# A change to a kernel

A Trainium2 kernel in raw Bass. Each change is traced through the code before it is run; then its result is given, and at the end why.

## The inputs

The reference program's inputs, by name, type and shape:

~~~text
x: float32 [16, 256, 128]
ctx_768: float32 [16, 64, 96]
mask_1x1xSxS2_bk0: bool [1, 1, 256, 64]
g_xattn: float32 [4]
g_ffn: float32 [4]
L0_xattn_Wq: float32 [128, 512]
L0_xattn_Wk: float32 [96, 512]
L0_xattn_Wv: float32 [96, 512]
L0_xattn_Wo: float32 [512, 128]
L0_xattn_bo: float32 [128]
L0_ffn_gate_w: float32 [8, 128]
L0_ffn_down_w: float32 [8, 64, 128]
L0_ffn_down_b: float32 [8, 64]
L0_ffn_up_w: float32 [8, 128, 64]
L0_ffn_up_b: float32 [8, 128]
L1_xattn_wq: float32 [128, 128]
L1_xattn_bq: float32 [128]
L1_xattn_wk: float32 [96, 128]
L1_xattn_bk: float32 [128]
L1_xattn_wv: float32 [96, 128]
L1_xattn_bv: float32 [128]
L1_xattn_wo: float32 [128, 128]
L1_xattn_bo: float32 [128]
L1_ffn_router_w: float32 [128, 8]
L1_ffn_router_b: float32 [8]
L1_ffn_we_gate: float32 [8, 128, 128]
L1_ffn_we_up: float32 [8, 128, 128]
L1_ffn_we_down: float32 [8, 128, 128]
L2_xattn_Wq: float32 [128, 1024]
L2_xattn_Wk: float32 [96, 1024]
L2_xattn_Wv: float32 [96, 1024]
L2_xattn_Wo: float32 [1024, 128]
L2_xattn_bo: float32 [128]
L2_ffn_gate_w: float32 [8, 128]
L2_ffn_gate_bias: float32 [8]
L2_ffn_w1: float32 [8, 128, 128]
L2_ffn_w3: float32 [8, 128, 128]
L2_ffn_w2: float32 [8, 128, 128]
L2_ffn_sw1: float32 [256, 128]
L2_ffn_sw3: float32 [256, 128]
L2_ffn_sw2: float32 [128, 256]
L3_xattn_ln_gamma: float32 [128]
L3_xattn_ln_beta: float32 [128]
L3_xattn_Wq: float32 [128, 1024]
L3_xattn_Wkv: float32 [96, 2048]
L3_xattn_Wo: float32 [1024, 128]
L3_xattn_bo: float32 [128]
L3_ffn_clip_x: float32 [1]
L3_ffn_clip_down: float32 [1]
L3_ffn_w_gate: float32 [352, 128]
L3_ffn_w_up: float32 [352, 128]
L3_ffn_w_down: float32 [128, 352]
~~~

## The kernel

This version passes the check below. Parts that the changes do not touch are left out, as marked.

~~~python
from contextlib import ExitStack
import concourse.bass as bass
from concourse import mybir
F32 = mybir.dt.float32
BF16 = mybir.dt.bfloat16
F32R = mybir.dt.float32r
U8 = mybir.dt.uint8
I32 = mybir.dt.int32
ALU = mybir.AluOpType
ACT = mybir.ActivationFunctionType
AX = mybir.AxisListType
ds = bass.ds
P = 128
BATCHES = 16
SEQ = 256
D = 128
KEYS = 64
DC = 96
TILES = BATCHES * SEQ // P
BANK = 512
GROUPS = TILES // 4
EPS = 1e-5
EXPERTS = 8
BN = 64
OPENING_BATCH = {12: -5, 13: -4, 14: -3}
MAGIC = 12582912.0
QMAX = 127.0
NEG = -1e30
BIG = 3e38
# ... lines 30 to 43 left out
ATTN = []
for _l, (_heads, _dh, _rows) in enumerate([(8, 64, DC), (16, 8, DC + 1), (16, 64, DC), (16, 64, DC)]):
    ATTN.append(Layer(_l, _heads, _dh, _rows, ATTN[:]))
FIRST, LAST = -5, 36
DRAIN = range(TILES - 2, TILES + 3)
OPENING = (-5, -4, -3)
OPENING_EXPERT = {0: -5, 2: -4, 4: -3}
class Signals:
    def __init__(self, sem):
# ... lines 53 to 58 left out
        self.f0_loaded = sem("f0_loaded")
# ... lines 60 to 62 left out
        self.consts_made = sem("consts_made")
# ... lines 64 to 114 left out
        self.f0_logits = sem("f0_logits")
        self.f0_exp = sem("f0_exp")
        self.f0_picks_T = sem("f0_picks_T")
        self.f0_gates_T = sem("f0_gates_T")
        self.f0_idx = sem("f0_idx")
        self.f0_T_evac = sem("f0_T_evac")
        self.f0_cols = sem("f0_cols")
        self.f0_cols_evac = sem("f0_cols_evac")
        self.table_warm = sem("table_warm")
        self.wd_made = sem("wd_made")
        self.wu_made = sem("wu_made")
        self.up0_done = sem("up0_done")
        self.act0_done = sem("act0_done")
        self.down0_done = sem("down0_done")
        self.x0_done = sem("x0_done")
        self.router_done = sem("router_done")
        self.router_evac = sem("router_evac")
        self.xnT_copied = sem("xnT_copied")
        self.w2_low = sem("w2_low")
# ... lines 134 to 169 left out
def opening(step):
    for t in OPENING:
        step(t, t % 4, t // 4)
def beside(step, t, between):
    step(t, t % 4, t // 4, between)
def steps(eng, step):
    for t in range(OPENING[-1] + 1, 4):
        step(t, t % 4, t // 4)
    with eng.Fori(1, 6) as i:
        for r in range(4):
            step(4 * i + r, r, i)
    for t in range(24, LAST):
        step(t, t % 4, t // 4)
def is_tile(n):
    return not isinstance(n, int) or 0 <= n < TILES
def is_pair(n):
    return not isinstance(n, int) or 0 <= n < BATCHES // 2
def is_batch(b):
    return not isinstance(b, int) or 0 <= b < BATCHES
def done(eng, sem, n):
    if not isinstance(n, int) or n >= 0:
        eng.wait_ge(sem, n + 1)
def link(eng, sm, count):
    def step_done(ins):
        count[0] += 1
        ins.then_inc(sm, 1)
        eng.wait_ge(sm, count[0])
    return step_done
def flamingo_program(nc, io):
    with ExitStack() as ctx:
        def sb(name, shape, dt=F32):
            return ctx.enter_context(nc.sbuf_tensor(name, shape, dt))
        def ps(name, shape, dt=F32):
            return ctx.enter_context(nc.psum_tensor(name, shape, dt))
        def sem(name):
            return ctx.enter_context(nc.semaphore(name))
        S = [ps("S0", [P, 1024]), ps("S1", [P, 1024])]
        PT = ps("PT", [P, 1024])
        GV = ps("GV", [P, BANK])
        OX = ps("OX", [P, BANK])
# ... lines 210 to 213 left out
        def wT_bank(c):
            return halves(S[1 - c // 2 % 2])[c % 2]
# ... lines 216 to 220 left out
        G = arena[:, 4096:8192].rearrange("p (n c) -> p n c", n=4)
        V = arena[:, 8192:10240].rearrange("p (n c) -> p n c", n=2)
# ... lines 223 to 229 left out
        M = sb("M", [P, 16, D])
        N = sb("N", [P, 16, D])
        ctx_b = sb("ctx_b", [P, 2, KEYS])
        ident = sb("ident", [P, P])
        ident_bf = sb("ident_bf", [P, P], BF16)
        ones = sb("ones", [P, P])
# ... lines 236 to 261 left out
        xT = sb("xT", [P, 2, P])
        stats2 = sb("stats2", [P, 4, 6])
        mv2 = sb("mv2", [P, 4, 2])
        rstd2 = sb("rstd2", [P, 4, 2])
        xn2 = sb("xn2", [P, 2, D])
        nmax = sb("nmax", [P, 2, 16])
        zsum = sb("zsum", [P, 2, 16])
        zinv = sb("zinv", [P, 2, 16])
        pT = sb("pT", [P, 2, 1024])
        wd_all = sb("wd_all", [P, EXPERTS * BN])
        wd_sel = arena[:, 2048:4096].rearrange("p (b c) -> p b c", b=BATCHES)
        wu_sel = arena[:, 8192:10240].rearrange("p (b d) -> p b d", b=BATCHES)
        h0 = arena[:, 7168:8192].rearrange("p (a t) -> p a t", a=4)
        db_in = sb("db_in", [8, BN])
        upb_in = sb("upb_in", [8, D])
        gwT = sb("gwT", [P, 2, 8])
        router_w = sb("router_w", [P, 8])
        router_b = sb("router_b", [P, 8])
        gbias = sb("gbias", [P, 8])
        pooled = sb("pooled", [P, BATCHES])
        picks0 = sb("picks0", [1, BATCHES, 2], I32)
# ... lines 283 to 286 left out
        ra = sb("ra", [P, TILES, 8])
# ... lines 288 to 321 left out
        row_scale = sb("row_scale", [P, D])
        magic = sb("magic", [P, 1])
        neg_magic = sb("neg_magic", [P, 1])
        moe1_flat = moe1[:, :, :, :].rearrange("p a e n -> p (a e n)")
        xq = moe1_flat[:, 0:2048].bitcast(BF16).rearrange("p (g t) -> p g t", g=GROUPS)
        y = moe1_flat[:, 2048:3072].rearrange("p (a q d) -> p a q d", a=2, q=4)
        silu3 = moe2_flat[:, 0:1536].rearrange("p (c t) -> p c t", c=3)
        hq = moe2_flat[:, 1536:3072].bitcast(BF16).rearrange("p (a c t) -> p a c t", a=2, c=3)
        s = Signals(sem)
        stored = [s.out_stored0, s.out_stored1]
        ffn_tiles = {1: 8, 2: 10}
        k0 = {1: 0, 2: GROUPS * 8}
        x_tok = io["x"].rearrange("b (h p) d -> p (b h) d", p=P)
        out_tok = io["out"].rearrange("b (h p) d -> p (b h) d", p=P)
        block = ctx.enter_context(nc.Block())
        @block.sync
        def _(sp):
            def load(dst, src, sm):
                sp.dma_start(dst, src).then_inc(sm, 16)
# ... lines 341 to 371 left out
            load(ln_g[:, :], io["L3_xattn_ln_gamma"].rearrange("(p a) -> p a", a=1), s.small_loaded)
            load(ln_b[:, :], io["L3_xattn_ln_beta"].rearrange("(p a) -> p a", a=1), s.small_loaded)
            load(bq_in[:, :], io["L1_xattn_bq"].rearrange("(p a) -> p a", a=1), s.small_loaded)
            load(wvT1[:, :], io["L1_v_T"], s.small_loaded)
            load(router_b[:, :], io["L1_ffn_router_b"].partition_broadcast(P), s.small_loaded)
            load(gbias[:, :], io["L2_ffn_gate_bias"].partition_broadcast(P), s.small_loaded)
            load(gwT[:, :, :].rearrange("p a e -> p (a e)"), io["gates_T"], s.small_loaded)
            load(mask_in[:, :, :], io["mask_1x1xSxS2_bk0"].rearrange("a b (h p) k -> p (a b h) k", p=P), s.small_loaded)
            sp.wait_ge(s.consts2, 4)
            load(wd_all[:, :], io["L0_down_T"], s.f0_loaded)
            for n in range(2):
                load(wu_all[BN * n:BN * n + BN, :], io["L0_up_T"], s.f0_loaded)
            load(upb_in[:, :], io["L0_ffn_up_b"], s.f0_loaded)
            load(db_in[:, :], io["L0_ffn_down_b"], s.f0_loaded)
            for n, w in enumerate(("we_gate", "we_up", "we_down")):
                load(moe1[:, n, :, :], io["L1_ffn_" + w].rearrange("e d f -> d e f"), s.f1_loaded)
            load(router_w[:, :], io["L1_ffn_router_w"], s.f1_loaded)
            for n, w in enumerate(("w1", "w3", "w2")):
                load(moe2_in[:, n, 0:8, :], io["L2_ffn_" + w].rearrange("e f d -> f e d"), s.f2_loaded)
# ... lines 391 to 404 left out
        W_LOADS = [64, 128, 192, 256]
        @block.gpsimd
        def _(pool):
            pool.memset(ident[:, :], 0.0).then_inc(s.consts_made, 1)
            pool.memset(ones[:, :], 1.0).then_inc(s.consts_made, 1)
            pool.memset(neg_half[:, :], -0.5).then_inc(s.consts_made, 1)
            pool.memset(eps[:, :], EPS).then_inc(s.consts_made, 1)
            pool.memset(magic[:, :], MAGIC).then_inc(s.consts_made, 1)
            pool.memset(neg_magic[:, :], -MAGIC).then_inc(s.consts_made, 1)
            pool.memset(hmask[:, :], 1.0).then_inc(s.consts_made, 1)
            pool.memset(q_in[:, :, :, :], 0.0).then_inc(s.consts_made, 1)
            pool.iota(rev[:, :], pattern=[[-1, 8]], base=8, channel_multiplier=0,
                      allow_small_or_imprecise_dtypes=True).then_inc(s.consts_made, 1)
            pool.wait_ge(s.consts_made, 9)
            pool.affine_select(out=ident[:, :], in_=ident[:, :], compare_op=ALU.not_equal, fill=1.0, base=0,
                               pattern=[[-1, P]], channel_multiplier=1).then_inc(s.consts2, 1)
            pool.affine_select(out=hmask[:, :], in_=hmask[:, :], compare_op=ALU.is_ge, fill=0.0, base=0,
                               pattern=[[-8, 16]], channel_multiplier=1).then_inc(s.consts2, 1)
            pool.wait_ge(s.consts2, 2)
            pool.tensor_copy(ident_bf[:, :], ident[:, :]).then_inc(s.consts2, 1)
            pool.affine_select(out=hmask[:, :], in_=hmask[:, :], compare_op=ALU.is_ge, fill=0.0, base=7,
                               pattern=[[8, 16]], channel_multiplier=-1).then_inc(s.consts2, 1)
            def attention(a):
                steps_of_layer = sum(TILES * (1 if b.l != 3 else 6) for b in ATTN[:a.l])
                per = 6 if a.l == 3 else 1
                def step(t, r, i, between=None):
                    T = a.tile0 + t
                    b = 2 * i + (r + 3) // 2
                    if r % 2 == 1 and is_batch(b):
                        par = ((r + 3) // 2) % 2
                        done(pool, s.v_done, a.fill0 + a.halves * (b - 2) + a.halves - 1)
                        pool.tensor_copy(ctx_b[0:DC + 1, par, :], ctxT[0:DC + 1, ds(b * KEYS, KEYS)]).then_inc(s.ctx_b_done, 1)
                    if a.l == 0 and isinstance(t, int) and t in (25, 27):
                        pool.wait_ge(s.small_loaded, SMALL)
# ... lines 439 to 442 left out
                    if is_tile(n):
                        j = r
                        done(pool, s.mv_done, a.tile0 + n)
                        pool.tensor_tensor(rstd[:, j, 0:1], mv[:, j, 1:2], eps[:, :], ALU.add).then_inc(s.rstd_step, 1)
                        pool.wait_ge(s.rstd_step, steps_of_layer + per * n + 1)
                        if a.l != 3:
                            pool.tensor_tensor(rstd[:, j, 1:2], rstd[:, j, 0:1], neg_half[:, :], ALU.pow).then_inc(s.rstd_done, 1)
                        else:
# ... lines 451 to 455 left out
                            pool.wait_ge(s.rstd_step, steps_of_layer + per * n + 4)
                            pool.tensor_tensor(rstd[:, j, 3:4], rstd[:, j, 3:4], eps[:, :], ALU.add).then_inc(s.rstd_step, 1)
                            pool.wait_ge(s.rstd_step, steps_of_layer + per * n + 5)
                            pool.tensor_tensor(rstd[:, j, 3:4], rstd[:, j, 3:4], neg_half[:, :], ALU.pow).then_inc(s.rstd_step, 1)
# ... lines 460 to 462 left out
                    if is_tile(n):
                        done(pool, s.mv2_done, a.tile0 + n)
                        pool.tensor_tensor(rstd2[:, q, 0:1], mv2[:, q, 1:2], eps[:, :], ALU.add).then_inc(s.rstd2_step, 1)
                        pool.wait_ge(s.rstd2_step, a.tile0 + n + 1)
                        pool.tensor_tensor(rstd2[:, q, 1:2], rstd2[:, q, 0:1], neg_half[:, :], ALU.pow).then_inc(s.rstd2_done, 1)
# ... lines 468 to 487 left out
            def split(high, low, src, sm, n):
                pool.tensor_copy(high, src).then_inc(sm, 1)
                pool.wait_ge(sm, n + 1)
                pool.tensor_tensor(low, src, high.bitcast(F32), ALU.subtract).then_inc(sm, 1)
            def split_tokens(l, g, par):
                split(xh[:, par, :].rearrange("p a t -> p (a t)"), xl[:, par, :].rearrange("p a t -> p (a t)"),
                      xnT[:, ds(g * BANK, BANK)], s.x_split, 2 * (GROUPS * (l - 1) + g))
            def moe_splits(l):
                E, K0 = ffn_tiles[l], k0[l]
                pool.wait_ge(s.xnT_copied, TILES * l)
                for g in range(2):
                    split_tokens(l, g, slice(g, g + 1))
                with pool.Fori(2, GROUPS) as g:
                    pool.wait_ge(s.gu_done, E * g + (K0 - E))
                    split_tokens(l, g, ds(g % 2, 1))
            pool.wait_ge(s.consts2, 4)
            pool.wait_ge(s.ctxT_evac, 2)
            step = attention(ATTN[0])
            opening(step)
            steps(pool, step)
            pool.wait_ge(s.g_done, ATTN[1].gfill0)
            pool.wait_ge(s.attn_w_loaded, W_LOADS[1])
            pool.tensor_copy(wq1, wq_in[:, 0:P]).then_inc(s.wq1_copied, 1)
            pool.wait_ge(s.out_done, TILES)
            pool.wait_ge(s.f0_loaded, F0)
            pool.wait_ge(s.f0_idx, 1)
            picked = [pool.alloc_register(f"down_pick{n}") for n in range(4)]
            for b in range(0, BATCHES, 2):
                pool.load(picked, picks0[0:1, b:b + 2, :].rearrange("p b k -> p (b k)"))
                for n in range(4):
                    e = pool.snap(picked[n], min_val=0, max_val=EXPERTS - 1)
                    ins = pool.tensor_copy(wd_sel[:, b + n // 2, BN * (n % 2):BN * (n % 2) + BN], wd_all[:, ds(e * BN, BN)])
                    if n % 2:
                        ins.then_inc(s.wd_made, 1)
            pool.wait_ge(s.m_evac, ATTN[2].mn0)
            pool.wait_ge(s.mn_done, ATTN[2].mn0)
            step = attention(ATTN[1])
            opening(step)
            steps(pool, step)
            moe_splits(1)
            qround = link(pool, s.q_round, [0])
            pool.wait_ge(s.q_step, Q3["inverses"])
            for n in range(9):
# ... lines 531 to 543 left out
            def over_partitions(n):
                pool.wait_ge(s.amax_done, n + 1)
                pool.partition_all_reduce(gmax[:, n:n + 1], amax1[:, n:n + 1], P, bass.bass_isa.ReduceOp.max).then_inc(s.gmax_done, 1)
            over_partitions(0)
            for g in range(2, GROUPS):
# ... lines 549 to 552 left out
            def add_y(g, r):
                done(pool, s.y_mul, g)
                pool.tensor_tensor(x[:, ds(4 * g, 4), :], y[:, r, :, :], x[:, ds(4 * g, 4), :], ALU.add).then_inc(s.y_done, 1)
            for r in range(2):
                add_y(r, r)
# ... lines 558 to 561 left out
        def _(act):
# ... lines 563 to 565 left out
            def gates():
                act.wait_ge(s.gates_loaded, GATES)
                act.activation(tg[:, :], gates_in[:, :], ACT.Tanh).then_inc(s.tg_made, 1)
                act.activation(sig[:, :], clip_in[:, :], ACT.Exp, scale=-1.0).then_inc(s.sig_exp, 1)
                act.wait_ge(s.tg_made, 1)
            def prep(a, between=None):
                K = a.K
# ... lines 573 to 586 left out
            def keys1(q):
                act.wait_ge(s.kT_done, q + 1)
                act.activation(kT[:, BANK * q:BANK * q + BANK], S[0][:, BANK * q:BANK * q + BANK], ACT.Copy).then_inc(s.m_evac, 1)
            def values1(q):
                a1 = ATTN[1]
                act.wait_ge(s.mn_done, a1.mn0 + q + 1)
                by_parity = N[0:a1.K, 8 * q:8 * q + 8, :].rearrange("p (c e) d -> p e c d", e=2)
                for e in range(2):
                    ins = act.activation(by_parity[:, e, :, :], n1_banks[q][e][0:a1.K, :].rearrange("p (c d) -> p c d", d=D),
                                         ACT.Identity, scale=tg[0:a1.K, 1:2])
                ins.then_inc(s.n_evac, 1)
            def attention(a):
                routed, rt0 = a.l in (1, 2), TILES * (a.l - 1)
                def step(t, r, i, between=None):
                    if a.l == 0 and isinstance(t, int):
                        if t in (32, 33):
# ... lines 603 to 622 left out
                    if is_tile(n):
                        done(act, s.xT2_done, a.tile0 + n)
                        dst = xn2T[:, (r + 1) % 2, :] if routed else xnT[:, ds(n * P, P)]
                        act.activation(dst, OX[:, P:2 * P], ACT.Copy, accum_out=token_sum[:, ds(n, 1)] if a.l == 0 else None).then_inc(s.xT2_evac, 1)
                    if routed and is_tile(t - 4):
                        done(act, s.router_done, rt0 + t - 4)
                        act.activation(lg[:, ds(t - 4, 1), :].rearrange("p a e -> p (a e)"), OX[:, 3 * P:3 * P + 8],
                                       ACT.Copy).then_inc(s.router_evac, 1)
                    def filled(k):
# ... lines 632 to 645 left out
                        if k == 0:
                            done(act, s.out_done, a.tile0 + 2 * b - 3)
                        act.activation(V[:, ((r + 2) // 2) % 2, BANK * k:BANK * k + BANK], GV[:, :], ACT.Copy).then_inc(s.v_evac, 1)
                    if a.halves == 2:
                        filled(0)
# ... lines 651 to 657 left out
                    if a.small and is_tile(t + 3):
                        done(act, s.q1_done, t + 3)
                        done(act, s.scores_done, a.tile0 + t + 1)
                        act.activation(qT[:, (r + 3) % 2, :], GV[:, 0:P], ACT.Identity, scale=a.scale, bias=bq_scaled[:, :]).then_inc(s.q1_evac, 1)
                    if between:
                        between()
                    filled(a.halves - 1)
                    if routed and is_tile(t - 3):
                        act.wait_ge(s.xT2_evac, a.tile0 + t - 2)
                        act.activation(xnT[:, ds((t - 3) * P, P)], xn2T[:, (r + 1) % 2, :], ACT.Copy).then_inc(s.xnT_copied, 1)
                return step
            prep(ATTN[0], gates)
# ... lines 670 to 682 left out
            def gelu(b):
                done(act, s.up0_done, b)
                done(act, s.down0_done, b - 4)
                act.activation(h0[:, b % 4, :], S[b // 2 % 2][:, BANK * (b % 2):BANK * (b % 2) + SEQ], ACT.Gelu,
                               bias=w0col[:, 1, b:b + 1]).then_inc(s.act0_done, 1)
# ... lines 688 to 695 left out
                def one(k, e):
                    done(act, s.gu_done, k)
                    done(act, s.hid_done, k - 2)
                    act.activation(silu[:, e % 2, :], S[0][:, BANK * (e % 2):BANK * (e % 2) + BANK], ACT.Silu).then_inc(s.silu_done, 1)
# ... lines 700 to 712 left out
            def second_exp():
                act.wait_ge(s.route_step, ROUTE["exp1_ready"])
                act.activation(r2[:, :], r1[:, :], ACT.Exp).then_inc(s.route_exp, 1)
# ... lines 716 to 736 left out
            def gate3(g):
                act.activation(xnT[:, ds(g * BANK, BANK)], xnT[:, ds(g * BANK, BANK)], ACT.Identity,
                               scale=sx[:, 1:2], bias=magic[:, :]).then_inc(s.x_scaled, 1)
            def integers_x(g):
                if isinstance(g, int) and g < 2:
                    act.wait_ge(s.x01_clamped, g + 1)
                else:
                    done(act, s.xq_clamped, g - 2)
                act.activation(xq[:, ds(g, 1), :].rearrange("p a t -> p (a t)"), xnT[:, ds(g * BANK, BANK)], ACT.Identity,
                               bias=neg_magic[:, :]).then_inc(s.xq_made, 1)
            def silu_of(g, c):
                done(act, s.gu3_done, 3 * g + c)
                done(act, s.h3_done, 3 * (g - 1) + c)
                src = S[0][:, BANK * c:BANK * c + BANK] if c < 2 else PT[:, 0:BANK]
                act.activation(silu3[:, c, :], src, ACT.Silu, scale=gscale[:, c:c + 1]).then_inc(s.silu3_done, 1)
            def group3(g):
                for c in range(3):
                    silu_of(g, c)
                if not isinstance(g, int) or g + 3 < GROUPS:
                    gate3(g + 3)
                if not isinstance(g, int) or g + 2 < GROUPS:
                    integers_x(g + 2)
# ... lines 759 to 768 left out
            def scale_h2(g):
                hv = hid3[:, 2, g * BANK:(g + 1) * BANK]
                act.activation(hv, hv, ACT.Identity, scale=sx[:, 3:4], bias=magic[:, :]).then_inc(s.h2_scaled, 1)
            def integers_h(g):
                done(act, s.h_scaled, g)
                done(act, s.h2_scaled, g)
                done(act, s.down3_done, g - 2)
                act.activation(hq[:, g % 2, :, :], hid3[:, :, g * BANK:(g + 1) * BANK], ACT.Identity, bias=neg_magic[:, :]).then_inc(s.hq_made, 1)
# ... lines 777 to 783 left out
        def _(dve):
            dve.memset(ctxT[DC:P, :], 1.0).then_inc(s.ctx_ones, 1)
            def prep(a):
                if a.l:
                    dve.wait_ge(s.add_row_made, 2 * a.l)
                dve.tensor_scalar(add_row[:, :], bo_in[:, a.l, :], tg[:, a.l:a.l + 1], 1.0 if a.small else 1.0 / a.H, ALU.mult, ALU.mult).then_inc(s.add_row_made, 1)
                dve.wait_ge(s.add_row_made, 2 * a.l + 1)
                row = N[DC:DC + 1, 0:a.H, :]
                bias = add_row[DC:DC + 1, :].unsqueeze(1).to_broadcast([1, a.H, D])
                if a.small:
                    dve.wait_ge(s.n_evac, a.mn0 + a.H // 8)
                    dve.tensor_tensor(row[:, 0, :], row[:, 0, :], add_row[DC:DC + 1, :], ALU.add).then_inc(s.add_row_made, 1)
                else:
                    dve.tensor_copy(row, bias).then_inc(s.add_row_made, 1)
            def attention(a):
                H = a.H
                W = H * KEYS
                def tokens(n):
                    return x[:, ds(n, 1), :].rearrange("p a d -> p (a d)")
                def step(t, r, i, between=None):
                    if is_tile(t - 1):
                        T, xt = a.tile0 + t - 1, tokens(t - 1)
                        dve.wait_ge(s.out_done, T + 1)
                        if a.l == 3:
                            dve.scalar_tensor_tensor(out=xt, in0=OX[:, 2 * P:3 * P], scalar=mask_row[:, (r + 1) % 2:(r + 1) % 2 + 1], in1=xt,
                                                     op0=ALU.add, op1=ALU.add).then_inc(s.x_done, 1)
                        else:
                            dve.tensor_tensor(xt, OX[:, 2 * P:3 * P], xt, ALU.add).then_inc(s.x_done, 1)
                    if is_tile(t + 4):
                        dve.bn_stats(stats[:, r, :], tokens(t + 4)).then_inc(s.stats_done, 1)
# ... lines 814 to 821 left out
                    if a.l == 3 and is_tile(t - 3):
                        dve.wait_ge(s.xn2_done, a.tile0 + t - 2)
                        dve.tensor_reduce(amax_x[:, ds(t - 3, 1)], xn2[:, (r + 1) % 2, :], AX.X, ALU.max,
                                          apply_absolute_value=True).then_inc(s.amax_x_done, 1)
                    if is_tile(t - 1):
                        dve.bn_stats(stats2[:, (r + 3) % 4, :], xt).then_inc(s.stats2_done, 1)
# ... lines 828 to 832 left out
                    if is_tile(n):
                        T, p, j = a.tile0 + n, r % 2, (r + 2) % 4
                        sc = S[p][:, 0:W].rearrange("p (h k) -> p h k", h=H)
                        dve.wait_ge(s.scores_done, T + 1)
                        dve.tensor_reduce(nmax[:, p, 0:H], sc, AX.X, ALU.max, negate=True).then_inc(s.max_done, 1)
                    if is_tile(t + 4):
                        dve.bn_aggr(mv[:, r, :], stats[:, r, :]).then_inc(s.mv_done, 1)
                    if is_tile(t - 1):
                        dve.bn_aggr(mv2[:, (r + 3) % 4, :], stats2[:, (r + 3) % 4, :]).then_inc(s.mv2_done, 1)
                    if is_tile(n):
                        dve.wait_ge(s.max_done, T + 1)
                        done(dve, s.turned, a.half0 + a.halves * (n - 4) + a.halves - 1)
                        dve.tensor_tensor(probs[:, j, 0:W].rearrange("p (h k) -> p h k", h=H), sc,
                                          nmax[:, p, 0:H].unsqueeze(2).to_broadcast([P, H, KEYS]), ALU.add).then_inc(s.sub_done, 1)
                    n = t + 1
                    if is_tile(n):
                        T, p, j = a.tile0 + n, (r + 1) % 2, (r + 1) % 4
                        dve.wait_ge(s.exp_done, T + 1)
                        dve.tensor_reduce(zsum[:, p, 0:H], probs[:, j, 0:W].rearrange("p (h k) -> p h k", h=H), AX.X,
                                          ALU.add).then_inc(s.sum_done, 1)
                        dve.wait_ge(s.sum_done, T + 1)
                        done(dve, s.probs_done, T - 2)
# ... lines 855 to 858 left out
                    if is_tile(n):
                        T = a.tile0 + n
# ... lines 861 to 881 left out
            def at(name):
                assert ROUTE[name] == route_count[0], (name, route_count[0])
# ... lines 884 to 889 left out
            dve.wait_ge(s.small_loaded, SMALL)
            dve.tensor_scalar(bq_scaled[:, :], bq_in[:, :], ATTN[1].scale, None, ALU.mult).then_inc(s.bq_made, 1)
            mstep = link(dve, s.mask_made, [0])
            mstep(dve.tensor_copy(mask_f[:, :, :], mask_in[:, :, :]))
# ... lines 894 to 909 left out
            at("exp0_ready")
            route(dve.scalar_tensor_tensor(out=A0, in0=E0, scalar=0.0, in1=rv, op0=ALU.is_equal, op1=ALU.mult))
            route(dve.tensor_reduce(T12[:, 0:1], A0, AX.X, ALU.max))
            route(dve.tensor_scalar(one, A0, T12[:, 0:1], None, ALU.is_equal))
            route(dve.scalar_tensor_tensor(out=B0, in0=one, scalar=-BIG, in1=E0, op0=ALU.mult, op1=ALU.add))
            route(dve.tensor_reduce(second, B0, AX.X, ALU.max))
            at("second0_ready")
            route(dve.scalar_tensor_tensor(out=A0, in0=B0, scalar=second, in1=rv, op0=ALU.is_equal, op1=ALU.mult))
            route(dve.tensor_reduce(T12[:, 1:2], A0, AX.X, ALU.max))
            at("picked0")
            route(dve.tensor_scalar(two, A0, T12[:, 1:2], None, ALU.is_equal))
            dve.wait_ge(s.f0_exp, 2)
            route(dve.scalar_tensor_tensor(out=total, in0=total, scalar=1e-8, in1=e2, op0=ALU.mult, op1=ALU.add))
            route(dve.tensor_scalar(total, total, 1.0, None, ALU.add))
            route(dve.reciprocal(first, total))
            route(dve.tensor_scalar(W12[:, 0:1], first, tg[0:16, 4:5], None, ALU.mult))
            route(dve.tensor_tensor(W12[:, 1:2], W12[:, 0:1], e2, ALU.mult))
            route(dve.tensor_scalar(Z0, one, W12[:, 0:1], None, ALU.mult))
            route(dve.scalar_tensor_tensor(out=Z0, in0=two, scalar=W12[:, 1:2], in1=Z0, op0=ALU.mult, op1=ALU.add))
            for k in range(2):
                route(dve.tensor_scalar(ra[0:16, 2 * k:2 * k + 2, :].rearrange("p a e -> p (a e)"), ident[0:16, 0:16], W12[:, k:k + 1], None, ALU.mult))
            at("gates0")
            dve.wait_ge(s.f0_picks_T, 1)
            dve.tensor_scalar(picks0[:, :, :].rearrange("p b k -> p k b"), GV[0:1, 0:32].rearrange("p (k b) -> p k b", k=2), -1.0, 8.0, ALU.mult, ALU.add).then_inc(s.f0_idx, 1)
            dve.wait_ge(s.f0_loaded, F0)
            dve.wait_ge(s.f0_idx, 1)
            dve.wait_ge(s.f0_cols_evac, 1)
            picked = [dve.alloc_register(f"up_pick{n}") for n in range(4)]
            def up_weights(b):
                if b % 2 == 0:
                    dve.load(picked, picks0[0:1, b:b + 2, :].rearrange("p b k -> p (b k)"))
                for k in range(2):
                    rows = slice(BN * k, BN * k + BN)
                    e = dve.snap(picked[2 * (b % 2) + k], min_val=0, max_val=EXPERTS - 1)
                    ins = dve.tensor_scalar(wu_sel[rows, b, :], wu_all[rows, ds(e * D, D)], w0col[rows, 0, b:b + 1], None, ALU.mult)
                ins.then_inc(s.wu_made, 1)
            def add0(b):
                done(dve, s.down0_done, b)
                xb = x[:, 2 * b:2 * b + 2, :].rearrange("p t d -> p (t d)")
                dve.tensor_tensor(xb, PT[:, BANK * (b % 2):BANK * (b % 2) + SEQ], xb, ALU.add).then_inc(s.x0_done, 1)
            for b in range(3):
                up_weights(b)
            prep(ATTN[1])
            step1 = attention(ATTN[1])
            for b in range(BATCHES):
                def batch():
                    if b + 3 < BATCHES:
                        up_weights(b + 3)
                    add0(b)
# ... lines 959 to 961 left out
                else:
                    batch()
            dve.wait_ge(s.x0_done, BATCHES)
            steps(dve, step1)
            def bct(v):
                return v.unsqueeze(2).to_broadcast([P, TILES, 8])
# ... lines 968 to 988 left out
                def product(k, e):
                    done(dve, s.silu_done, k)
                    done(dve, s.down_done, k - 2)
                    dve.tensor_tensor(hid[:, e % 2, :], S[1][:, BANK * (e % 2):BANK * (e % 2) + BANK], silu[:, e % 2, :],
                                      ALU.mult).then_inc(s.hid_done, 1)
                def gather(k, g, e):
                    done(dve, s.down_done, k)
                    done(dve, s.acc_done, k - 1)
                    for q in range(4):
                        xt = x[:, ds(4 * g + q, 1), :].rearrange("p a d -> p (a d)")
                        ins = dve.scalar_tensor_tensor(
                            out=xt, in0=PT[:, BANK * (e % 2) + P * q:BANK * (e % 2) + P * q + P],
                            scalar=gate[:, ds(4 * g + q, 1), e:e + 1].rearrange("p a b -> p (a b)"), in1=xt,
                            op0=ALU.mult, op1=ALU.add)
                    ins.then_inc(s.acc_done, 1)
# ... lines 1004 to 1016 left out
                    def product_gather():
                        if e + 1 < E:
                            product(K0 + E * g + e + 1, e + 1)
                        gather(K0 + E * g + e, g, e)
# ... lines 1021 to 1074 left out
            def clamp(g):
                xg = xnT[:, g * BANK:(g + 1) * BANK]
                done(dve, s.x_scaled, g)
                dve.tensor_scalar(xg, xg, MAGIC + QMAX, MAGIC - QMAX - 1.0, ALU.min, ALU.max).then_inc(s.x01_clamped, 1)
            def product(g, c):
                done(dve, s.silu3_done, 3 * g + c)
                src = S[1][:, BANK * c:BANK * c + BANK] if c < 2 else PT[:, BANK:2 * BANK]
                dve.scalar_tensor_tensor(out=hid3[:, c, ds(g * BANK, BANK)], in0=src, scalar=gscale[:, 3 + c:4 + c],
                                         in1=silu3[:, c, :], op0=ALU.mult, op1=ALU.mult).then_inc(s.h3_done, 1)
            def maximum(g):
                done(dve, s.h3_done, 3 * g + 2)
                dve.tensor_reduce(amax[:, ds(g, 1)], hid3[:, :, ds(g * BANK, BANK)], AX.XY, ALU.max, apply_absolute_value=True).then_inc(s.q3_step, 1)
# ... lines 1087 to 1105 left out
            def scale_h(g):
                hv = hid3[:, 0:2, g * BANK:(g + 1) * BANK]
                dve.tensor_scalar(hv, hv, sx[:, 3:4], MAGIC, ALU.mult, ALU.add).then_inc(s.h_scaled, 1)
            def clamp_h(g):
                hv = hq[:, g % 2, :, :]
                done(dve, s.hq_made, g)
                dve.tensor_scalar(hv, hv, QMAX, -QMAX - 1.0, ALU.min, ALU.max).then_inc(s.h_clamped, 1)
            def scale_y(g):
                r = g % 2
                done(dve, s.down3_done, g)
                done(dve, s.y_done, g - 2)
                dve.tensor_tensor(y[:, r, :, :], PT[:, BANK * r:BANK * r + BANK].rearrange("p (t d) -> p t d", d=D),
                                  row_scale[:, :].unsqueeze(1).to_broadcast([P, 4, D]), ALU.mult).then_inc(s.y_mul, 1)
# ... lines 1119 to 1127 left out
        def _(pe):
            def mm(out, lhsT, rhs, start=True, stop=True):
                return pe.matmul(out, lhsT, rhs, start=start, stop=stop)
            def keep_busy(count, bank):
                for _ in range(count):
                    mm(bank[:, 0:P], ones[:, :], ones[:, :])
# ... lines 1134 to 1142 left out
            def prep(a):
                K = a.K
# ... lines 1145 to 1174 left out
            def keys1():
                K = DC + 1
                pe.wait_ge(s.attn_w_loaded, W_LOADS[1])
                for q in range(2):
                    mm(S[0][:, BANK * q:BANK * q + BANK], wk_in[0:K, 0:P], ctxT[0:K, BANK * q:BANK * q + BANK]).then_inc(s.kT_done, 1)
            def values1(q):
                K = DC + 1
                pe.wait_ge(s.kvm_made, q + 1)
                if q == 1:
                    pe.wait_ge(s.m_evac, ATTN[1].mn0 + 1)
                for h in range(8):
                    cols = slice(P * (h // 2), P * (h // 2) + P)
                    ins = mm(n1_banks[q][h % 2][0:K, cols], (kvm_a, kvm_b)[q][:, h, :], wo_in[:, 0:P])
                ins.then_inc(s.mn_done, 1)
            def attention(a):
                H, K = a.H, a.K
                routed, rt0 = a.l in (1, 2), TILES * (a.l - 1)
                def step(t, r, i, between=None):
# ... lines 1193 to 1226 left out
                    if routed and is_tile(t - 4):
                        pe.wait_ge(s.xT2_evac, a.tile0 + t - 3)
                        if a.l == 1:
                            pe.wait_ge(s.f1_loaded, 64)
                        mm(OX[:, 3 * P:3 * P + 8], xn2T[:, r % 2, :], router_w[:, :] if a.l == 1 else gwT[:, 1, :]).then_inc(s.router_done, 1)
                    if is_tile(t + 3):
                        pe.wait_ge(s.xn_done, a.tile0 + t + 4)
                        pe.transpose(OX[:, 0:P], xn[:, (r + 3) % 2, :], ident[:, :]).then_inc(s.xT_done, 1)
                    if is_tile(t - 3):
                        pe.wait_ge(s.xn2_done, a.tile0 + t - 2)
                        pe.transpose(OX[:, P:2 * P], xn2[:, (r + 1) % 2, :], ident[:, :]).then_inc(s.xT2_done, 1)
                    def fill(k):
                        if r % 2 == 1:
# ... lines 1240 to 1253 left out
                        else:
# ... lines 1255 to 1258 left out
                            if k == 0:
                                pe.wait_ge(s.ctx_b_done, BATCHES * a.l + b + 1)
                                m = b + 1 if not isinstance(b, int) else min(b + 1, BATCHES - 1)
                                if a.small:
# ... lines 1263 to 1275 left out
                    def turn(k):
                        pe.wait_ge(s.probs_done, a.tile0 + t + 1)
                        done(pe, s.turned_evac, a.half0 + a.halves * (t - 1) + k)
                        for c in range(4):
                            o = BANK * k + P * c
                            ins = pe.transpose(PT[:, o:o + P], probs[:, r, o:o + P], ident[:, :])
                        ins.then_inc(s.turned, 1)
# ... lines 1283 to 1309 left out
                    if a.small and is_tile(t + 3):
# ... lines 1311 to 1313 left out
                        else:
                            done(pe, s.v_evac, a.fill0 + a.halves * (2 * i + (r + 1) // 2) + a.halves - 1)
                        mm(GV[:, 0:P], wq1, xT[:, (r + 3) % 2, :]).then_inc(s.q1_done, 1)
                    if between:
                        between()
# ... lines 1319 to 1331 left out
            pe.wait_ge(s.xT2_evac, TILES)
            pe.wait_ge(s.f0_loaded, F0)
            pe.wait_ge(s.small_loaded, SMALL)
            pe.wait_ge(s.n_evac, ATTN[2].mn0)
            keep_busy(WARM_POOLED, S[1])
            pe.wait_ge(s.route_step, ROUTE["pooled"])
            mm(OX[0:16, 0:8], pooled[:, :], gwT[:, 0, :]).then_inc(s.f0_logits, 1)
            keep_busy(WARM_PICKS, S[1])
            pe.wait_ge(s.route_step, ROUTE["picked0"])
            for k in range(2):
                ins = pe.transpose(GV[0:1, 16 * k:16 * k + 16], lg[0:16, 3, 2 + k:3 + k], ident[0:16, 0:16])
            ins.then_inc(s.f0_picks_T, 1)
            pe.wait_ge(s.route_step, ROUTE["gates0"])
            for n, v in enumerate((oh1[0:16, 0, :], oh2[0:16, 0, :], lg[0:16, 2, :])):
                ins = pe.transpose(PT[0:8, 16 * n:16 * n + 16], v, ident[0:16, 0:16])
            ins.then_inc(s.f0_gates_T, 1)
            pe.wait_ge(s.f0_T_evac, 1)
            for k in range(2):
                rows = slice(BN * k, BN * k + BN)
                mm(PT[rows, BANK:BANK + 16], ones[0:16, 0:BN], ra[0:16, 2 * k:2 * k + 2, :].rearrange("p a e -> p (a e)"))
                ins = mm(PT[rows, BANK + 16:BANK + 32], db_in[:, :], w0T[:, k, :])
            ins.then_inc(s.f0_cols, 1)
            pe.wait_ge(s.f0_idx, 1)
            pe.wait_ge(s.m_evac, ATTN[2].mn0)
            keep_busy(WARM_COLUMNS, S[1])
            pe.wait_ge(s.f0_cols_evac, 1)
            def up0(b):
                pe.wait_ge(s.wd_made, b + 1)
                done(pe, s.act0_done, b - 4)
                mm(S[b // 2 % 2][:, BANK * (b % 2):BANK * (b % 2) + SEQ], wd_sel[:, b, :], xnT[:, SEQ * b:SEQ * b + SEQ]).then_inc(s.up0_done, 1)
            def down0(b):
                o = BANK * (b % 2)
                pe.wait_ge(s.wu_made, b + 1)
                done(pe, s.act0_done, b)
                done(pe, s.x0_done, b - 2)
                mm(PT[:, o:o + SEQ].rearrange("p (q d) -> p q d", q=2), w0T[:, 2, b:b + 1].to_broadcast([8, P]),
                   upb_in[:, :].unsqueeze(1).to_broadcast([8, 2, D]), stop=False)
                for q in range(2):
                    ins = mm(PT[:, o + P * q:o + P * q + P], h0[:, b % 4, P * q:P * q + P], wu_sel[:, b, :], start=False, stop=q == 1)
                ins.then_inc(s.down0_done, 1)
# ... lines 1372 to 1375 left out
            for b in range(BATCHES):
                def batch():
                    if b + 3 < BATCHES:
                        up0(b + 3)
                    down0(b)
                if b in OPENING_BATCH:
                    beside(step1, OPENING_BATCH[b], batch)
                else:
                    batch()
            pe.wait_ge(s.x0_done, BATCHES)
            def moe(l, step, down_w):
                E, K0 = ffn_tiles[l], k0[l]
# ... lines 1388 to 1400 left out
                def down(k, e):
                    done(pe, s.hid_done, k)
                    done(pe, s.acc_done, k - 2)
                    for q in range(4):
                        o = BANK * (e % 2) + P * q
                        ins = mm(PT[:, o:o + P], hid[:, e % 2, P * q:P * q + P], down_w[:, e, :])
                    ins.then_inc(s.down_done, 1)
# ... lines 1408 to 1419 left out
                    def next_gate_up():
                        if e + 1 < E:
                            gate_up(K0 + E * g + e + 1, g, e + 1)
# ... lines 1423 to 1454 left out
            for n in range(3):
# ... lines 1456 to 1459 left out
                ins.then_inc(s.q_done, 1)
            mm(GV[:, 0:D], ones[:, :], row_d[:, :]).then_inc(s.q3_rs, 1)
            pe.wait_ge(s.q_evac, 4)
            def gate_up3(g):
                done(pe, s.xq_made, g)
                rhs = xq[:, ds(g, 1), :].rearrange("p a t -> p (a t)")
                for c in range(3):
                    done(pe, s.silu3_done, 3 * (g - 1) + c)
                    mm(S[0][:, BANK * c:BANK * c + BANK] if c < 2 else PT[:, 0:BANK], wq3[:, 0, c, :], rhs)
                    done(pe, s.h3_done, 3 * (g - 1) + c)
                    mm(S[1][:, BANK * c:BANK * c + BANK] if c < 2 else PT[:, BANK:2 * BANK], wq3[:, 1, c, :], rhs).then_inc(s.gu3_done, 1)
            gate_up3(0)
            with pe.Fori(1, GROUPS) as g:
                gate_up3(g)
            def down3(g, r):
                done(pe, s.h_clamped, g)
                if not isinstance(g, int) or g >= 2:
                    done(pe, s.y_mul, g - 2)
                for q in range(4):
                    for c in range(3):
                        ins = mm(PT[:, BANK * r + P * q:BANK * r + P * q + P], hq[:, r, c, P * q:P * q + P], wq3[:, 2, c, :],
                                 start=(c == 0), stop=(c == 2))
                ins.then_inc(s.down3_done, 1)
            pe.wait_ge(s.h3_done, 3 * GROUPS)
            down3(0, 0)
            down3(1, 1)
            with pe.Fori(1, 4) as i:
                for r in range(2):
                    down3(2 * i + r, r)
GATES = 5 * 16
SMALL = 11 * 16
F0 = 5 * 16
WARM_UP, WARM_WEIGHTS, WARM_MN, WARM_DRAIN = 8, 2, 6, 2
WARM_POOLED, WARM_PICKS, WARM_COLUMNS = 4, 14, 6
ROUTE = {"pooled": 1, "exp0_ready": 3, "second0_ready": 8, "picked0": 10, "gates0": 20, "exp1_ready": 33, "exp2_ready": 42}
Q3 = {"inverses": 6, "weights": 10, "x_scale": 3, "h_scale": 3 + GROUPS + 2}
_INS = ["x", "ctx_768", "mask_1x1xSxS2_bk0", "g_xattn", "g_ffn",
        "L0_xattn_Wq", "L0_xattn_Wk", "L0_xattn_Wv", "L0_xattn_Wo", "L0_xattn_bo",
        "L0_ffn_down_b", "L0_ffn_up_b",
        "L1_xattn_wq", "L1_xattn_bq", "L1_xattn_wk", "L1_xattn_bk",
        "L1_xattn_wo", "L1_xattn_bo",
        "L1_ffn_router_w", "L1_ffn_router_b", "L1_ffn_we_gate", "L1_ffn_we_up", "L1_ffn_we_down",
        "L2_xattn_Wq", "L2_xattn_Wk", "L2_xattn_Wv", "L2_xattn_Wo", "L2_xattn_bo",
        "L2_ffn_gate_bias", "L2_ffn_w1", "L2_ffn_w3", "L2_ffn_w2", "L2_ffn_sw1", "L2_ffn_sw3",
# ... lines 1504 to 1506 left out
def kernel(**inputs):
    import numpy as np
    import concourse.bacc as bacc
    from concourse.bass_utils import run_bass_kernel_spmd
    nc = bacc.Bacc("TRN2", target_bir_lowering=False, num_devices=1)
    arrays, io = {}, {}
    laid_out = {
        "gates_T": np.concatenate([np.asarray(inputs["L0_ffn_gate_w"]).T, np.asarray(inputs["L2_ffn_gate_w"]).T], axis=1),
        "L1_v_T": np.concatenate([np.asarray(inputs["L1_xattn_wv"]), np.asarray(inputs["L1_xattn_bv"])[None, :]], axis=0).T,
        "L0_down_T": np.asarray(inputs["L0_ffn_down_w"]).transpose(2, 0, 1).reshape(D, EXPERTS * BN),
        "L0_up_T": np.asarray(inputs["L0_ffn_up_w"]).transpose(2, 0, 1).reshape(BN, EXPERTS * D),
    }
    for name in _INS:
        laid_out[name] = inputs[name]
    for name in laid_out:
        a = np.ascontiguousarray(laid_out[name])
        arrays[f"in_{name}"] = a
        io[name] = nc.dram_tensor(f"in_{name}", a.shape, mybir.dt.from_np(a.dtype), kind="ExternalInput").ap()
    io["out"] = nc.dram_tensor("out", (BATCHES, SEQ, D), F32, kind="ExternalOutput").ap()
# ... lines 1526 to 1529 left out
~~~

## The check

Each version is built for the chip and then run in the instruction-level simulator with its race detector on. The run must end, and the outputs must be finite and agree with the reference within bounds. A version can fail by a data race, a semaphore race, a deadlock, NaN or inf, wrong values, a read of memory that it has not written, or a refusal by the build. The simulator fills memory that was never written with NaN and refuses most reads of bytes that still belong to an earlier tile. The race detector takes semaphore waits and drains, with what follows from them, as order. Queue order serves between TensorE's matmuls and transposes, except in the row-tile case below; on another engine it does not order a compute instruction's write after an earlier compute instruction's read, whatever the distance. It also counts as data races, when nothing orders them, two engines on one PSUM bank and 32-partition quadrant, reads included; two matmuls from different row tiles of one tiling mode into one bank and quadrant; and two Pool instructions in which different Q7 cores both read or both write the same 16 partitions, the cores being counted from each operand's start partition. A wait on an engine's compute instruction covers its earlier compute instructions. Most reads of SBUF or PSUM bytes last written under another tensor's name are refused, padding included.

## Change 1, to the kernel above

~~~diff
--- before.py
+++ after.py
@@ -121,7 +121,9 @@
         self.f0_cols = sem("f0_cols")
         self.f0_cols_evac = sem("f0_cols_evac")
         self.table_warm = sem("table_warm")
-        self.wd_made = sem("wd_made")
+        self.wd_made = [sem(f"wd_made{b}") for b in range(BATCHES)]
+        self.f0_rows = sem("f0_rows")
+        self.f0_rows_T = sem("f0_rows_T")
         self.wu_made = sem("wu_made")
         self.up0_done = sem("up0_done")
         self.act0_done = sem("act0_done")
@@ -268,7 +270,8 @@
         zsum = sb("zsum", [P, 2, 16])
         zinv = sb("zinv", [P, 2, 16])
         pT = sb("pT", [P, 2, 1024])
-        wd_all = sb("wd_all", [P, EXPERTS * BN])
+        rows0 = sb("rows0", [P, 2 * BATCHES], I32)
+        row_base = sb("row_base", [P, 1])
         wd_sel = arena[:, 2048:4096].rearrange("p (b c) -> p b c", b=BATCHES)
         wu_sel = arena[:, 8192:10240].rearrange("p (b d) -> p b d", b=BATCHES)
         h0 = arena[:, 7168:8192].rearrange("p (a t) -> p a t", a=4)
@@ -378,7 +381,6 @@
             load(gwT[:, :, :].rearrange("p a e -> p (a e)"), io["gates_T"], s.small_loaded)
             load(mask_in[:, :, :], io["mask_1x1xSxS2_bk0"].rearrange("a b (h p) k -> p (a b h) k", p=P), s.small_loaded)
             sp.wait_ge(s.consts2, 4)
-            load(wd_all[:, :], io["L0_down_T"], s.f0_loaded)
             for n in range(2):
                 load(wu_all[BN * n:BN * n + BN, :], io["L0_up_T"], s.f0_loaded)
             load(upb_in[:, :], io["L0_ffn_up_b"], s.f0_loaded)
@@ -415,7 +417,9 @@
             pool.memset(q_in[:, :, :, :], 0.0).then_inc(s.consts_made, 1)
             pool.iota(rev[:, :], pattern=[[-1, 8]], base=8, channel_multiplier=0,
                       allow_small_or_imprecise_dtypes=True).then_inc(s.consts_made, 1)
-            pool.wait_ge(s.consts_made, 9)
+            pool.iota(row_base[:, :], pattern=[[0, 1]], base=8 * P, channel_multiplier=1,
+                      allow_small_or_imprecise_dtypes=True).then_inc(s.consts_made, 1)
+            pool.wait_ge(s.consts_made, 10)
             pool.affine_select(out=ident[:, :], in_=ident[:, :], compare_op=ALU.not_equal, fill=1.0, base=0,
                                pattern=[[-1, P]], channel_multiplier=1).then_inc(s.consts2, 1)
             pool.affine_select(out=hmask[:, :], in_=hmask[:, :], compare_op=ALU.is_ge, fill=0.0, base=0,
@@ -510,15 +514,12 @@
             pool.tensor_copy(wq1, wq_in[:, 0:P]).then_inc(s.wq1_copied, 1)
             pool.wait_ge(s.out_done, TILES)
             pool.wait_ge(s.f0_loaded, F0)
-            pool.wait_ge(s.f0_idx, 1)
-            picked = [pool.alloc_register(f"down_pick{n}") for n in range(4)]
-            for b in range(0, BATCHES, 2):
-                pool.load(picked, picks0[0:1, b:b + 2, :].rearrange("p b k -> p (b k)"))
-                for n in range(4):
-                    e = pool.snap(picked[n], min_val=0, max_val=EXPERTS - 1)
-                    ins = pool.tensor_copy(wd_sel[:, b + n // 2, BN * (n % 2):BN * (n % 2) + BN], wd_all[:, ds(e * BN, BN)])
-                    if n % 2:
-                        ins.then_inc(s.wd_made, 1)
+            pool.wait_ge(s.f0_rows, 1)
+            for b in range(BATCHES):
+                for k in range(2):
+                    n = BATCHES * k + b
+                    pool.indirect_dma_start(wd_sel[:, b, BN * k:BN * k + BN], None, io["L0_down_T"],
+                                            bass.IndirectOffsetOnAxis(ap=rows0[:, n:n + 1], axis=0)).then_inc(s.wd_made[b], 16)
             pool.wait_ge(s.m_evac, ATTN[2].mn0)
             pool.wait_ge(s.mn_done, ATTN[2].mn0)
             step = attention(ATTN[1])
@@ -916,7 +917,11 @@
             at("second0_ready")
             route(dve.scalar_tensor_tensor(out=A0, in0=B0, scalar=second, in1=rv, op0=ALU.is_equal, op1=ALU.mult))
             route(dve.tensor_reduce(T12[:, 1:2], A0, AX.X, ALU.max))
+            for k in range(2):
+                route(dve.tensor_scalar(ra[0:16, 4 + 2 * k:6 + 2 * k, :].rearrange("p a e -> p (a e)"), ident[0:16, 0:16], T12[:, k:k + 1], None, ALU.mult))
             at("picked0")
+            dve.wait_ge(s.f0_rows_T, 1)
+            dve.tensor_scalar(rows0[:, :], GV[:, 32:64], -float(P), row_base[:, :], ALU.mult, ALU.add).then_inc(s.f0_rows, 1)
             route(dve.tensor_scalar(two, A0, T12[:, 1:2], None, ALU.is_equal))
             dve.wait_ge(s.f0_exp, 2)
             route(dve.scalar_tensor_tensor(out=total, in0=total, scalar=1e-8, in1=e2, op0=ALU.mult, op1=ALU.add))
@@ -1339,6 +1344,10 @@
             keep_busy(WARM_PICKS, S[1])
             pe.wait_ge(s.route_step, ROUTE["picked0"])
             for k in range(2):
+                ins = mm(GV[:, 32 + 16 * k:48 + 16 * k], ones[0:16, :], ra[0:16, 4 + 2 * k:6 + 2 * k, :].rearrange("p a e -> p (a e)"))
+            ins.then_inc(s.f0_rows_T, 1)
+            pe.wait_ge(s.f0_rows, 1)
+            for k in range(2):
                 ins = pe.transpose(GV[0:1, 16 * k:16 * k + 16], lg[0:16, 3, 2 + k:3 + k], ident[0:16, 0:16])
             ins.then_inc(s.f0_picks_T, 1)
             pe.wait_ge(s.route_step, ROUTE["gates0"])
@@ -1356,7 +1365,7 @@
             keep_busy(WARM_COLUMNS, S[1])
             pe.wait_ge(s.f0_cols_evac, 1)
             def up0(b):
-                pe.wait_ge(s.wd_made, b + 1)
+                pe.wait_ge(s.wd_made[b], 32)
                 done(pe, s.act0_done, b - 4)
                 mm(S[b // 2 % 2][:, BANK * (b % 2):BANK * (b % 2) + SEQ], wd_sel[:, b, :], xnT[:, SEQ * b:SEQ * b + SEQ]).then_inc(s.up0_done, 1)
             def down0(b):
@@ -1488,10 +1497,10 @@
                     down3(2 * i + r, r)
 GATES = 5 * 16
 SMALL = 11 * 16
-F0 = 5 * 16
+F0 = 4 * 16
 WARM_UP, WARM_WEIGHTS, WARM_MN, WARM_DRAIN = 8, 2, 6, 2
 WARM_POOLED, WARM_PICKS, WARM_COLUMNS = 4, 14, 6
-ROUTE = {"pooled": 1, "exp0_ready": 3, "second0_ready": 8, "picked0": 10, "gates0": 20, "exp1_ready": 33, "exp2_ready": 42}
+ROUTE = {"pooled": 1, "exp0_ready": 3, "second0_ready": 8, "picked0": 12, "gates0": 22, "exp1_ready": 35, "exp2_ready": 44}
 Q3 = {"inverses": 6, "weights": 10, "x_scale": 3, "h_scale": 3 + GROUPS + 2}
 _INS = ["x", "ctx_768", "mask_1x1xSxS2_bk0", "g_xattn", "g_ffn",
         "L0_xattn_Wq", "L0_xattn_Wk", "L0_xattn_Wv", "L0_xattn_Wo", "L0_xattn_bo",
@@ -1513,7 +1522,7 @@
     laid_out = {
         "gates_T": np.concatenate([np.asarray(inputs["L0_ffn_gate_w"]).T, np.asarray(inputs["L2_ffn_gate_w"]).T], axis=1),
         "L1_v_T": np.concatenate([np.asarray(inputs["L1_xattn_wv"]), np.asarray(inputs["L1_xattn_bv"])[None, :]], axis=0).T,
-        "L0_down_T": np.asarray(inputs["L0_ffn_down_w"]).transpose(2, 0, 1).reshape(D, EXPERTS * BN),
+        "L0_down_T": np.asarray(inputs["L0_ffn_down_w"]).transpose(0, 2, 1).reshape(EXPERTS * D, BN),
         "L0_up_T": np.asarray(inputs["L0_ffn_up_w"]).transpose(2, 0, 1).reshape(BN, EXPERTS * D),
     }
     for name in _INS:
~~~

### Trace

1. The hunks, in order.
 - Signals: `wd_made` becomes 16 semaphores, and `f0_rows` and `f0_rows_T` are new.
 - Buffers: `wd_all` [128,512] fp32 goes; `rows0` [128,32] I32 and `row_base` [128,1] fp32 arrive.
 - Sync queue: the load of `wd_all` on `f0_loaded` goes.
 - Pool constants: an iota fills `row_base`, and the wait rises from 9 to 10.
 - Pool selection: 32 register-indexed copies become 32 indirect DMAs into `wd_sel`. The wait on `f0_idx` becomes one on `f0_rows`.
 - Vector: two writes to `ra[0:16, 4:8, :]`, then `rows0` from `GV[:, 32:64]`.
 - TensorE: two matmuls into `GV[:, 32:64]`, then a wait on `f0_rows`.
 - `up0` waits on `wd_made[b]` for 32.
 - Constants: `F0` is 64, and ROUTE entries from `picked0` on rise by 2.
 - Host: `L0_down_T` becomes [1024, 64].

2. Is the layout of the table right? The old `transpose(2, 0, 1).reshape(D, EXPERTS * BN)` shows a source shaped (8, 64, 128). The new `transpose(0, 2, 1)` gives (8, 128, 64), reshaped to 1024 rows of 64. Row 128e+d holds the 64 down weights of expert e at input d. The old copy put `wd_all[d, 64e:64e+64]` into partition d, so partition p must now fetch row 128e+p.

3. Does `rows0` hold 128e+p? The passing code computes picks0 as -T12+8, so T12 = 8-e. The iota gives `row_base` = 8*128+p. The new expression is -128*(8-e)+1024+p = 128e+p. For e=0, p=0 this is -1024+1024 = 0. For e=3, p=5 it is -640+1029 = 389 = 3*128+5. For e=7, p=127 it is -128+1151 = 1023, the last row. All values are small integers, exact in fp32 and far below 2^24.

4. Does each column reach the right batch and pick? The new Vector lines write diag(T12[:,k]) over 16 columns into `ra` slots 4:6 for k=0 and 6:8 for k=1. `ones[0:16, :]` transposed times this diagonal puts T12[b,k] on all 128 partitions at column 32+16k+b. After the shift by 32, `rows0` column n=16k+b is `BATCHES * k + b`. For b=0,k=0 n=0; b=7,k=1 n=23; b=15,k=1 n=31. The destination `wd_sel[:, b, BN*k:BN*k+BN]` is the old slot of pick k.

5. Do the route counts agree? `second0_ready` is 8. The A0 product and the maximum make 10, and the two diagonals 12, equal to `picked0`. Then `two`, two updates of `total`, the reciprocal, two W12, two Z0 and two `ra` rows are 10 more, giving 22 = `gates0`. The later entries 33 and 42 move to 35 and 44 by the same 2. The new `rows0` instruction is outside `route`, so it adds none. Each `route` instruction is waited for, so T12 is complete before it becomes a scalar operand.

6. Can TensorE and Vector block each other? TensorE waits for `route_step` 12, which Vector reaches before waiting on `f0_rows_T`. TensorE issues the two matmuls and increments `f0_rows_T`. Vector then reads GV and increments `f0_rows`. TensorE waits on that before the transposes and `f0_picks_T`, which Vector needs only after `gates0`. No cycle is formed. Pool needs only `f0_rows` and older waits.

7. Is there a collision on bank GV? The matmuls write all four quadrants, where the old transposes wrote only quadrant 0. Among the earlier users of GV, the Activation evacuations `V[...] <- GV[:, :]` are full-partition reads that cover quadrant 0 too. TensorE stands behind `xT2_evac`, `n_evac` and the route chain, as the old writes did. The Vector read of `GV[:, 32:64]` comes after `f0_rows_T`, and the next TensorE write to the bank waits on `f0_rows`. The second matmul's start flag clears bits and leaves data, as the Trainium skill's page "PSUM — Partial Sum Buffer" states, so columns 32:48 survive. The read finds all 32 columns on all 128 partitions written.

8. Are the operands legal? `rows0` takes one PSUM tensor input, one immediate and one fp32 pointer scalar from SBUF; its output goes to SBUF as int32. Matmul operands share partitions 0:16. An indirect DMA issued from GpSimd is the form the Trainium skill's page "DMA: Bandwidth & Descriptors" assigns to that engine; dtypes are fp32 on both sides, the destination is SBUF, and each partition names its row once. There is no transpose, and destination elements within one DMA are distinct.

9. Who orders `row_base` for Vector? Pool waits `consts_made` 10 before its `consts2` increments, and all of its layer 0 work comes later. The new `rows0` line stands behind `f0_rows_T`, hence TensorE work that required `consts2` and the whole of layer 0. The iota is therefore complete and ordered. Any left-out wait for 9 on `consts_made` still covers the nine earlier Pool instructions, since the new iota is last.

10. Does dropping `f0_idx` on Pool free `wd_sel` too early? `wd_sel` is `arena[:, 2048:4096]`. Pool still waits `out_done` 32 and now `f0_rows`, which follows the same TensorE waits (`xT2_evac`, `n_evac`, route) as `f0_idx` did. Between them lie only later GV transposes and route arithmetic. The removed `pool.load` was the only Pool reader of `picks0` printed, and Vector keeps its own `f0_idx` wait. Pool's reads of `rows0` are ordered by `f0_rows`, and nothing writes `rows0` again.

11. Can `up0` read half-landed weights? Two DMAs increment `wd_made[b]` by 16 each, and TensorE waits for the total 32. For b=0, 7 and 15 the full count means both landed; no partial count is waited for, so sharing between the pair does no harm. A single semaphore over all 16 batches would have been open to early completions of later DMAs, and the array avoids that. Later writes into the arena after `x0_done` 16 follow `down0_done`, `act0_done` and `up0_done`, hence all DMAs.

12. Do `F0` and the resources fit? `f0_loaded` now receives two loads of `wu_all`, then `upb_in` and `db_in`: 4*16 = 64. SBUF shrinks by 2048 bytes per partition and grows by 132. Semaphores grow by 17; the `Signals` span is about 118 lines, so roughly 135 against the 256 on the core, of which some are reserved.

13. Could `ra` slots 4:8 overlap live data? The printed layer 0 uses of `ra` are slots 0:4. The views A0, B0, E0, `rv` and `total` are defined in left-out lines, so that alias cannot be tested. A later Vector write to these slots stands behind `f0_rows_T`, which covers the matmul reads.

14. Forecast: no printed line leads to a failure. The riskiest new access is the TensorE read of `wd_sel` filled by indirect DMA; `pe.wait_ge(s.wd_made[b], 32)` closes it, with the row numbers exact. What remains is the unseen aliasing and the builder's acceptance of the indirect form.

Verdict before the run: it passes the check (chance of passing: 82 in 100).

### Result

The version passed the check. It also gave the right result on a Trainium2 chip.

## Why change 1 passed

A near version failed with a semaphore race:

~~~text
SemaphoreRace: PE (I-8589) waits for semaphore $171 wd_made0 >= 32, which can be met by Pool (I-384) (incremented it to 16), Pool (I-387) (incremented it to 32) and also by Pool (I-408) (incremented it to 48), Pool (I-411) (incremented it to 64): on hardware the wait may pass after either.
~~~

From that version to this one:

~~~diff
--- before.py
+++ after.py
@@ -122,8 +122,5 @@
         self.f0_cols_evac = sem("f0_cols_evac")
         self.table_warm = sem("table_warm")
-        self.wd_made0 = sem("wd_made0")
-        self.wd_made1 = sem("wd_made1")
-        self.wd_made2 = sem("wd_made2")
-        self.wd_made3 = sem("wd_made3")
+        self.wd_made = [sem(f"wd_made{b}") for b in range(BATCHES)]
         self.f0_rows = sem("f0_rows")
         self.f0_rows_T = sem("f0_rows_T")
@@ -335,5 +332,4 @@
         hq = moe2_flat[:, 1536:3072].bitcast(BF16).rearrange("p (a c t) -> p a c t", a=2, c=3)
         s = Signals(sem)
-        wd_made = [s.wd_made0, s.wd_made1, s.wd_made2, s.wd_made3]
         stored = [s.out_stored0, s.out_stored1]
         ffn_tiles = {1: 8, 2: 10}
@@ -524,5 +520,5 @@
                     n = BATCHES * k + b
                     pool.indirect_dma_start(wd_sel[:, b, BN * k:BN * k + BN], None, io["L0_down_T"],
-                                            bass.IndirectOffsetOnAxis(ap=rows0[:, n:n + 1], axis=0)).then_inc(wd_made[b % 4], 16)
+                                            bass.IndirectOffsetOnAxis(ap=rows0[:, n:n + 1], axis=0)).then_inc(s.wd_made[b], 16)
             pool.wait_ge(s.m_evac, ATTN[2].mn0)
             pool.wait_ge(s.mn_done, ATTN[2].mn0)
@@ -1370,5 +1366,5 @@
             pe.wait_ge(s.f0_cols_evac, 1)
             def up0(b):
-                pe.wait_ge(wd_made[b % 4], 32 * (b // 4 + 1))
+                pe.wait_ge(s.wd_made[b], 32)
                 done(pe, s.act0_done, b - 4)
                 mm(S[b // 2 % 2][:, BANK * (b % 2):BANK * (b % 2) + SEQ], wd_sel[:, b, :], xnT[:, SEQ * b:SEQ * b + SEQ]).then_inc(s.up0_done, 1)
~~~

The place most likely to break is the handover of `wd_sel` to TensorE. Pool issues 32 indirect DMAs with no wait between them, two per batch. The code holds with one semaphore per batch: `.then_inc(s.wd_made[b], 16)` twice, then `pe.wait_ge(s.wd_made[b], 32)`. Since 2 * 16 = 32 is all that the semaphore ever receives, the wait needs both DMAs whole.

The near version used `wd_made[b % 4]` with `32 * (b // 4 + 1)`. Its message names `wd_made0 >= 32`, meetable by I-384 and I-387, or by I-408 and I-411. From the code, these are likely batch 0's pair and batch 4's pair. Nothing held batch 4's DMAs until the wait for batch 0 had passed or until batch 0's own DMAs had completed.

The rule comes from the message and from the Trainium skill's page "DMA: Bandwidth & Descriptors": up to 16 engines post their increments independently, so with two DMAs in flight on one semaphore, a later one's early increments can fill an earlier one's count. On a chip the near version is not run; by that page `up0(0)` could read rows not yet landed.

The row numbers also hold: `row_base` is 1024+p and T12 is 8-e, so `rows0` is 128e+p, at most 1023.

The trace in hindsight. The forecast was right, and step 11 decided it: a total of 32 on each batch's own semaphore, with the remark that one semaphore over all 16 batches would be open to later DMAs' early completions. The near version failed in that way with four semaphores.



Step 12's count of about 135 semaphores rests on left-out lines, and step 13 could not test whether `ra[0:16, 4:8, :]` aliases the route views. The pass shows that the semaphores fit, that any such alias does no harm in this build, and that the builder accepts the indirect form raised in step 14; it does not confirm the count itself. The correct chip result supports the row arithmetic of steps 2 to 4.

To carry over. When engine copies are replaced by DMAs issued without waits between them, check for each semaphore that every DMA able to increment it before the wait passes is included in the waited total or is ordered after the completion of the DMAs that the total counts; reusing a semaphore every fourth batch needs the later DMAs held back until that wait has passed or until the DMAs it counts have completed.
